# A change to a kernel

A Trainium2 kernel in Tile for eight cores. Each change is traced through the code before it is run; then its result is given, and at the end why.

## The inputs

From the reference program:

~~~python
kernel_name = 'mk_pixart_seq_d1_seqx_r4_4d4d7d'
~~~

The reference program's inputs, by name, type and shape, before any split over the cores:

~~~text
x: bfloat16 [4, 1024, 256]
cond_1024: bfloat16 [4, 256]
ctx_768: bfloat16 [4, 77, 192]
L0_xcond_ln1_w: bfloat16 [256]
L0_xcond_ln1_b: bfloat16 [256]
L0_xcond_g1_w: bfloat16 [256, 256]
L0_xcond_g1_b: bfloat16 [256]
L0_xcond_b1_w: bfloat16 [256, 256]
L0_xcond_b1_b: bfloat16 [256]
L0_xcond_ln2_w: bfloat16 [256]
L0_xcond_ln2_b: bfloat16 [256]
L0_xcond_g2_w: bfloat16 [256, 256]
L0_xcond_g2_b: bfloat16 [256]
L0_xcond_b2_w: bfloat16 [256, 256]
L0_xcond_b2_b: bfloat16 [256]
L0_xcond_sa_wq: bfloat16 [256, 1024]
L0_xcond_sa_wkv: bfloat16 [256, 2048]
L0_xcond_sa_wo: bfloat16 [1024, 256]
L0_xcond_sa_bo: bfloat16 [256]
L0_xcond_ca_lnc_w: bfloat16 [192]
L0_xcond_ca_lnc_b: bfloat16 [192]
L0_xcond_ca_wq: bfloat16 [256, 1024]
L0_xcond_ca_wkv: bfloat16 [192, 2048]
L0_xcond_ca_wo: bfloat16 [1024, 256]
L0_xcond_ca_bo: bfloat16 [256]
L0_xcond_ff_w1: bfloat16 [256, 1024]
L0_xcond_ff_b1: bfloat16 [1024]
L0_xcond_ff_w2: bfloat16 [1024, 256]
L0_xcond_ff_b2: bfloat16 [256]
~~~

## The kernel

This version passes the check below. Parts that the changes do not touch are left out, as marked.

~~~python
import contextlib
import ml_dtypes
import numpy as np
import concourse.bass as bass
import concourse.tile as tile
from concourse import mybir
from concourse.replica_groups import get_cc_xor_peer_info
F32 = mybir.dt.float32
BF = mybir.dt.bfloat16
FH = mybir.dt.float16
AF = mybir.ActivationFunctionType
ALU = mybir.AluOpType
# ... lines 13 to 15 left out
MC = 77
GROUPS = [list(range(8))]
# ... lines 18 to 31 left out
def _tok_order(t):
    return np.ascontiguousarray(t.reshape(32, 2, 128, 4).transpose(0, 1, 3, 2).reshape(32, 1024))
class Step:
    def __init__(self, fn, pe, posts, deps, acc, S, group, last, late):
        self.late = late
        self.fn, self.pe, self.posts, self.deps = fn, pe, posts, deps
        self.acc, self.S, self.group, self.last = acc, S, group, last
        self.done = False
        self.pe_end = self.ready = 0.0
class Order:
# ... lines 42 to 49 left out
        self.units, self.fill = [], []
        self.log = []
    def add(self, fn, pe=0.0, posts=(), deps=(), acc=0, S=0, group=None, last=True, unit=False, late=False):
        st = Step(fn, pe, [p if isinstance(p, list) else [(p,)] for p in posts], list(deps), acc, S, group, last, late)
        (self.units if unit else self.fill).append(st)
        return st
    def start(self, st):
        t = self.t
        for d in st.deps:
            d, after_pe = d if isinstance(d, tuple) else (d, False)
            if not d.done:
                return None
            t = max(t, (d.pe_end if after_pe else d.ready) + self.HOP)
        for objs, k in ((self.accs, st.acc), (self.Ss, st.S)):
            n = self.n_acc if objs is self.accs else 3
            for o in objs[len(objs) - n:len(objs) - n + k]:
                if o[0] is None:
                    return None
                t = max(t, o[0] + 0.06)
        if st.posts and not st.S:
            t = max(t, min(self.free[alt[0][0]] for alt in st.posts[0]) - 1.2 - st.pe)
        return t
    def emit(self, st, t):
        if st.pe and self.idle and t - self.t > 0.3:
            self.idle(int((t - self.t - 0.1) / 0.14))
        end = t + st.pe
        if st.pe:
            self.t = end
        new = []
        for objs, k in ((self.accs, st.acc), (self.Ss, st.S)):
            for _ in range(k):
                objs.append([None])
                new.append(objs[-1])
        if st.group is not None:
            st.group.extend(new)
            new = st.group if st.last else []
        if not st.posts and st.last:
            for o in new:
                o[0] = end
        picks = []
        at = end + self.HOP
        for i, alts in enumerate(st.posts):
            best = None
            for alt in alts:
                x = at
                for j, (e, c) in enumerate(alt):
                    x = max(x, self.free[e]) + c + self.HOP
                y = x + (2.0 if len(alts) > 1 and self.units and any(e == "A" for e, _ in alt) else 0.0)
                if best is None or y < best[0]:
                    best = (y, alt)
            alt = best[1]
            picks.append(alts.index(alt))
            for j, (e, c) in enumerate(alt):
                at = max(at, self.free[e]) + c
                self.free[e] = at
                if len(new) == len(st.posts) > 1:
                    if j == 0:
                        new[i][0] = at
                elif i == 0 and j == 0:
                    for o in new:
                        o[0] = at
                at += self.HOP
        st.pe_end, st.ready, st.done = end, at, True
        self.log.append((t, end, at))
        st.fn(*[p for p, a in zip(picks, st.posts) if len(a) > 1])
    def run_units(self):
        while self.units or any(st.group and not st.last for st in self.fill):
# ... lines 117 to 120 left out
    def step(self, ok):
# ... lines 122 to 126 left out
        for st in self.fill:
# ... lines 128 to 130 left out
            if best is None or t < best[0] - 0.05:
                best = (t, st)
            if t <= self.t + 0.02:
                break
        if self.units:
            t = self.start(self.units[0])
            if t is not None and (best is None or t <= best[0]):
                return self.emit(self.units.pop(0), t)
        assert best is not None, "no step can start"
        self.fill.remove(best[1])
        self.emit(best[1], best[0])
class Chunk:
    def __init__(self, name, t0, n):
        self.name, self.t0, self.n = name, t0, n
        self.nt = n // 128
        self.per = 512 // n
def kernel(tc, ins, outs):
    nc = tc.nc
    out = outs[0]
    pid = nc.sync.partition_id()
    h = pid % 2
    own0 = h * 512
    par0 = (1 - h) * 512
# ... lines 154 to 161 stand in the diff
    idb_d = nc.inline_tensor(np.eye(128).astype(ml_dtypes.bfloat16), name="ident_b")
    def G(n):
        return ins[P_ + n]
    with contextlib.ExitStack() as st:
        sb = st.enter_context(tc.tile_pool(name="sb", bufs=1))
        wk = st.enter_context(tc.tile_pool(name="wk", bufs=2))
        banks = contextlib.ExitStack()
        ps = banks.enter_context(tc.tile_pool(name="ps", bufs=3, space=PSUM))
        pa = banks.enter_context(tc.tile_pool(name="pa", bufs=2, space=PSUM))
        xt = sb.tile([128, 8, 256], BF, name="xt")
        x3 = ins["x"][0]
        sm = sb.tile([32, 128], BF, name="sm")
        nc.vector.memset(sm[:], 0.0)
        eps = sb.tile([128, 1], F32, name="eps")
# ... lines 176 to 183 stand in the diff
        def ld_row(eng, t, r, k, src, w=128):
            eng.dma_start(t[r:r + k, 0:w], src.rearrange("(a b) -> a b", b=w))
        nc.sync.dma_start(xt[:, 0:4, :], x3[bass.ds(par0, 512), :].rearrange("(p j) d -> p j d", j=4))
        identh = sb.tile([128, 128], FH, name="identh")
        identb = sb.tile([128, 128], BF, name="identb")
        nc.scalar.dma_start(identb[:], idb_d[:, :])
        ld_row(nc.scalar, sm, 0, 2, ins["cond_1024"][0])
        ld_row(nc.scalar, sm, 2, 2, G("ln1_w"))
        ld_row(nc.gpsimd, sm, 4, 2, G("ln1_b"))
        ld_row(nc.gpsimd, sm, 6, 2, G("g1_b"))
        ld_row(nc.scalar, sm, 8, 2, G("b1_b"))
        nc.gpsimd.dma_start(identh[:], idf_d[:, :])
        ld(nc.sync, gw["g1_w"][:], G("g1_w"))
        ld(nc.sync, gw["b1_w"][:], G("b1_w"))
        nc.scalar.preload_act_table_set("natural_log_exp_and_others")
        nc.sync.dma_start(xt[:, 4:8, :], x3[bass.ds(own0, 512), :].rearrange("(p j) d -> p j d", j=4))
        wkv = sb.tile([128, 2, 2, 512], BF, name="wkv")
        nc.sync.dma_start(wkv[:, 0, :, :], G("sa_wkv")[:, bass.ds(own0, 512)].rearrange("(k p) m -> p k m", p=128))
        wq = sb.tile([128, 2, 512], BF, name="wq")
        ld(nc.sync, wq[:], G("sa_wq"))
        tab = sb.tile([128, 2, 1024], FH, name="tab", tag="tab")
        td = tab_d[:, :].rearrange("(t p) n -> p t n", p=128)
# ... lines 206 to 213 stand in the diff
        nc.sync.dma_start(ckt[:], ck_d[:, :].rearrange("p (t n) -> p t n", t=2))
        cwkv = sb.tile([128, 4096], BF, name="cwkv", tag="cwkv")[0:96, :].rearrange("p (k m) -> p k m", k=2)
        ld(nc.sync, cwkv, G("ca_wkv"))
        wo = sb.tile([128, 4, 256], BF, name="wo")
        ld(nc.sync, wo[:], G("sa_wo"))
        ld(nc.sync, gw["g2_w"][:], G("g2_w"))
        ld(nc.sync, gw["b2_w"][:], G("b2_w"))
        cwq = sb.tile([128, 2, 1024], BF, name="cwq")
        ld(nc.sync, cwq[:], G("ca_wq"))
        cwo = sb.tile([128, 8, 256], BF, name="cwo")
        ld(nc.sync, cwo[:], G("ca_wo"))
        w1 = sb.tile([128, 2, 1024], BF, name="w1")
        ld(nc.sync, w1[:], G("ff_w1"))
        w2 = sb.tile([128, 8, 256], BF, name="w2")
        ld(nc.sync, w2[:], G("ff_w2"))
        for n, r, k in (("ln2_w", 0, 2), ("ln2_b", 2, 2), ("g2_b", 4, 2), ("b2_b", 6, 2), ("ff_b1", 8, 8)):
# ... lines 230 to 238 stand in the diff
        nc.gpsimd.memset(V2[:, :, 64:65], 1.0)
        pools = {"acc": pa}
        def acc(name="acc"):
            return pools["acc"].tile([128, 512], F32, name=name, tag="acc")
        def acc16(dt, name="acch"):
            return pools["acc"].tile([128, 1024], dt, name=name, tag="acc")
        def wide(name="S"):
            return ps.tile([128, 2, 512], F32, name=name, tag="S")
        def adaln_params(i, smx, smT, gn, bn, wcol, bcol, gcol):
            pg = acc("pg")
            for mi, n in enumerate((gn, bn)):
                for m in range(2):
# ... lines 251 to 253 left out
            T = sb.tile([128, 4], F32, name=f"T{i}")
            A = sb.tile([128, 2], F32, name=f"A{i}")
            B = sb.tile([128, 2], F32, name=f"B{i}")
            nc.vector.tensor_tensor(T[:], pg[:, 0:4], smT[:, gcol:gcol + 4], ALU.add)
            nc.vector.scalar_tensor_tensor(A[:], T[:, 0:2], 1.0, smT[:, wcol:wcol + 2], ALU.add, ALU.mult)
            nc.vector.scalar_tensor_tensor(B[:], T[:, 0:2], 1.0, smT[:, bcol:bcol + 2], ALU.add, ALU.mult)
            nc.vector.tensor_tensor(B[:], B[:], T[:, 2:4], ALU.add)
            return A, B
# ... lines 262 to 267 left out
        def ln_stats(stat_srcs, np_=128, defer=False):
# ... lines 269 to 271 left out
            rs = wk.tile([128, 4], F32, name="rs", bufs=4)
# ... lines 273 to 276 left out
        def ln_rs(n, mv, rs, np_=128):
# ... lines 278 to 280 left out
        def ln_z(tiles, mv, rs, np_=128):
# ... lines 282 to 287 left out
        def ln_T(z, n, yT, AB, n0, act=(0, 1)):
            A, B = AB
# ... lines 290 to 300 left out
        def mm2(dst, w, c, yt, n0, n):
            for k in range(2):
                nc.tensor.matmul(dst, w[:, k, c], yt[:, k, n0:n0 + n], start=(k == 0), stop=(k == 1))
# ... lines 304 to 308 left out
        yT = sb.tile([128, 2, 1024], FH, name="yT", tag="yT")
# ... lines 310 to 313 left out
        last_rope = []
        def rope_steps(w, col0, n0, n, dst, deps, fast=False):
            box = []
            deps = list(deps) + last_rope[-2:-1]
# ... lines 318 to 343 left out
        def k_steps(g, c, deps, fast=False):
            return rope_steps(wkv[:, 0], g * 256, c * 512, 512, lambda: KT[g][:, :, c * 512:(c + 1) * 512], deps, fast)
        def q_steps(g, ck, deps):
            def dst():
                QT[g, ck.name] = sb.tile([128, 2, ck.n], FH, name=f"QT{g}{ck.name}")
                return QT[g, ck.name]
            return rope_steps(wq, g * 256, ck.t0 * 128, ck.n, dst, deps)
        def v_proj(t):
            p = acc("pV")
            for k in range(2):
                nc.tensor.matmul(p[:], yT[:, k, t * 128:(t + 1) * 128], wkv[:, 1, k, :], start=(k == 0), stop=(k == 1))
            nc.vector.tensor_copy(V[:, t, :, 0:64], p[:].rearrange("p (h d) -> p h d", d=64))
        R1 = sb.tile([128, 8, 8], F32, name="R1")
        R2 = sb.tile([128, 4, 16], F32, name="R2")
        class Unit:
            def __init__(self, ck, g, kts, Pt):
                self.ck, self.g, self.kts, self.Pt = ck, g, kts, Pt
            def __call__(self):
                n = self.ck.n
                S = [wide() for _ in range(2)]
# ... lines 364 to 370 left out
                for a in range(2):
                    pt_ = wk.tile([128, 2, 512], BF, name="P", tag=f"P{a}", bufs=PBUFS[a])
# ... lines 373 to 375 left out
        def pv_norm(p, slots_q, slots_h, Obv, rv):
            ns = slots_q * slots_h
            v = p[:, 0:ns * 65].rearrange("p (q h e) -> p q h e", q=slots_q, h=slots_h)
            nc.vector.reciprocal(rv, v[:, :, :, 64])
            nc.vector.tensor_tensor(Obv, v[:, :, :, 0:64], rv.unsqueeze(3).broadcast_to([128, slots_q, slots_h, 64]), ALU.mult)
        def pv_atom(ck, g, Pt, i0, sl, box):
            Ob = OB[ck.name]
# ... lines 383 to 385 left out
            qt, i = sl // ck.per, i0 + sl % ck.per
            for kt in range(8):
                pt_, ki = Pt[kt, i // 2]
                c0 = ki * ck.n + qt * 128
                nc.tensor.matmul(p[:, sl * 65:sl * 65 + 65], pt_[:, i % 2, c0:c0 + 128],
                                 V[:, kt, g * 4 + i, :], start=(kt == 0), stop=(kt == 7))
            if sl == 3:
                hh = g * 4 + i0
                pv_norm(p, ck.nt, ck.per, Ob[:, :, hh * 64:(hh + ck.per) * 64].rearrange("p q (h d) -> p q h d", d=64),
                        R1[:, ck.t0:ck.t0 + ck.nt, hh:hh + ck.per])
        def pv_steps(ck, g, Pt, deps):
            out_ = []
            for i0 in range(0, 4, ck.per):
                box, group, prev = [], [], []
                for sl in range(4):
                    L_ = sl == 3
                    st_ = O.add(lambda i0=i0, sl=sl, box=box: pv_atom(ck, g, Pt, i0, sl, box), .3,
                                [("D", .6)] if L_ else [], list(deps) + prev, acc=1 if sl == 0 else 0, group=group, last=L_)
                    prev = [(st_, True)]
                    out_.append(st_)
            return out_
        def copy(o, i_, act):
            if act:
                nc.scalar.copy(o, i_)
            else:
                nc.vector.tensor_copy(o, i_)
        def o_T(Ob, OT, qt, nm, act=False):
            p = acc16(BF, "OTp")
# ... lines 414 to 428 stand in the diff
        OWN = [Chunk("a", 4, 256), Chunk("b", 6, 256)]
        OB = {c.name: sb.tile([128, c.nt, 512], BF, name=f"Ob{c.name}", tag=f"ob_{c.name}") for c in [C0] + OWN}
        OT = {c.name: sb.tile([128, 4, c.n], BF, name=f"OT{c.name}", tag=f"ot_{c.name}") for c in [C0] + OWN}
# ... lines 432 to 442 stand in the diff
            cst.append(ln_stats([ctx[:]], MC, defer=True))
        def ctx_rs():
            cst.append(ln_rs(1, *cst[0], MC))
        def ctx_T():
            zc = ln_z([ctx[:]], *cst[1], MC)
            pc = acc16(FH, "pc")
            for m in range(2):
                nc.tensor.transpose(pc[:96, m * 128:m * 128 + MC], zc[:MC, 0, m * 96:(m + 1) * 96], identh[:MC, :MC])
            for m in range(2):
                nc.vector.tensor_scalar(cT[:, m, :], pc[:96, m * 128:m * 128 + MC], smT2[:96, 16 + m:17 + m],
                                        smT2[:96, 18 + m:19 + m], ALU.mult, ALU.add)
        def ctx_k(g):
            p = acc("pK2")
            pv_ = p[:, 0:2 * MC].rearrange("p (e n) -> p e n", e=2)
            for e in range(2):
                mm2(pv_[:, e, :], cwkv, slice(g * 256 + e, g * 256 + 256, 2), cT, 0, MC)
            mc, ms = rope_tiles()
            for m_, ti in ((mc, 0), (ms, 1)):
# ... lines 461 to 470 stand in the diff
                nc.tensor.matmul(p[:MC, :], cT[:, k, :], cwkv[:, k, 1024 + g * 512:1024 + (g + 1) * 512],
                                 start=(k == 0), stop=(k == 1))
            nc.vector.tensor_copy(V2[:, g * 8:(g + 1) * 8, 0:64], p[:MC, :].rearrange("p (h d) -> p h d", d=64))
        POOL = [mybir.EngineType.Pool]
        def peer_send(cc, sem, dst, src, arm, rank_xor):
            pi = get_cc_xor_peer_info(arm.logical, rank_xor)
            cc.remote_dma(dst, src, remote_sem=sem, pid=pi.peer_pid, routing_id=pi.peer_routing_id,
                          dma_engine_mask=pi.peer_dma_mask)
        def arrivals(arm, rank_xor):
            return bin(get_cc_xor_peer_info(arm.logical ^ rank_xor, rank_xor).peer_dma_mask).count("1")
        def send_partial():
            flat = [t[:].rearrange("p a b -> p (a b)") for t in (recv, part)]
            with tc.collective(replica_groups=GROUPS, shared_outs=[flat[0]], sems=1) as cc:
                for arm in tc.SwitchCoreId(POOL, n=128):
                    peer_send(cc, cc.sems[0], *flat, arm, 1)
                    cc.wait_inc(cc.sems[0], arrivals(arm, 1), acquire=[flat[0]])
        EV = {}
        def ev_alloc(t0, tag, size):
            t = sb.tile([128, size], BF, name=f"every{t0}", tag=tag)[:, 0:4096].rearrange("p (t r f) -> p t r f", t=2, r=8)
            nc.gpsimd.memset(t[:, :, 1:8, :], 0.0)
            for i in range(2):
                EV[t0 + i] = t[:, i]
        def out_piece(cc, t):
            ev, sem = EV[t], cc.sems[t]
            for arm in tc.SwitchCoreId(POOL, n=128):
                r = arm.logical % 8
                if r:
                    peer_send(cc, sem, ev[:, r, :], ev[:, 0, :], arm, r)
                else:
                    cc.wait_entry_barrier(synchronizes=[])
                    cc.wait_inc(sem, sum(arrivals(arm, x) for x in range(1, 8)), acquire=[ev[:, 1:8, :]])
            nc.sync.dma_start(out.rearrange("b (r p j) d -> p (b r) j d", r=2, j=4)[:, :, t, :], ev)
        X1, X2, Y2, Y3, HT = {}, {}, {}, {}, {}
# ... lines 504 to 585 stand in the diff
            pd = wide("pd")
            def spin(n, w=256):
                for _ in range(n):
                    nc.tensor.matmul(pd[:, 0, 0:w], xt[:, 0, 0:128], xt[:, 0, 0:w], start=True, stop=True)
            def stats(t, j0, n):
                for j in range(j0, j0 + n):
                    nc.vector.bn_stats(t[0][:, j, :], xt[:, t[3] + j, :])
                    nc.vector.bn_aggr(t[1][:, j, :], t[0][:, j, :])
            def stat_tiles(c):
                return (wk.tile([128, 4, 6], F32, name="stt"), wk.tile([128, 4, 2], F32, name="mv", bufs=4),
                        wk.tile([128, 4], F32, name="rs", bufs=4), c)
# ... lines 597 to 599 left out
            condT = sb.tile([128, 2], BF, name="condT")
# ... lines 601 to 603 left out
            spin(4)
            AB1 = adaln_params(1, sm, smT, "g1_w", "b1_w", 2, 4, 6)
            spin(10)
            z0 = ln_z([xt[:, j, :] for j in range(4)], st0[1], st0[2])
            stats(st1, 0, 1)
            ln_T(z0, 4, yT, AB1, 0)
# ... lines 610 to 621 left out
            qs = wk.tile([128, 2, 512], FH, name="qs", tag="qs")
            ks = wk.tile([128, 2, 512], FH, name="ks", tag="qs")
            for e in range(2):
                nc.scalar.copy(qs[:, e, :], pQ[e])
            def products(ms_, src, sl, n):
                for m_, ti in zip(ms_, (0, 1)):
                    nc.vector.tensor_tensor(m_[:, :, 0:n], src, tab[:, ti, sl].unsqueeze(1).broadcast_to([128, 2, n]), ALU.mult)
            mk = rope_tiles()
            products(mk, pK0v, slice(0, 128), 128)
            rope_add(KT[0][:, :, 0:128], *mk, slice(0, 128), (nc.vector, nc.vector))
            for e in range(2):
                pKr = acc("pKr")
                mm2(pKr[:, 0:384], wk_, slice(e, 256, 2), yT, 128, 384)
                nc.scalar.copy(ks[:, e, 0:384], pKr[:, 0:384])
            spin(8)
            mq = rope_tiles()
            for e in range(2):
                stats(st1, 2 + e, 1)
                for m_, ti in zip(mq, (0, 1)):
                    nc.vector.tensor_tensor(m_[:, e, :], qs[:, e, :], tab[:, ti, 0:512], ALU.mult)
            ln_rs(4, st1[1], st1[2])
            rope_add(QT[0, "p"], *mq, slice(0, 512), (nc.vector, nc.vector))
            z1 = ln_z([xt[:, 4 + j, :] for j in range(4)], st1[1], st1[2])
            mk = rope_tiles()
            products(mk, ks[:, :, 0:384], slice(128, 512), 384)
# ... lines 647 to 653 stand in the diff
                        bx["stt"] = wk.tile([128, 4, 6], F32, name="stt")
                        bx["mv"] = wk.tile([128, 4, 2], F32, name="mv", bufs=4)
                        bx["rs"] = wk.tile([128, 4], F32, name="rs", bufs=4)
                    nc.vector.bn_stats(bx["stt"][:, j, :], srcs(j))
                    nc.vector.bn_aggr(bx["mv"][:, j, :], bx["stt"][:, j, :])
                def rs():
                    ln_rs(n, bx["mv"], bx["rs"])
                def zz():
                    bx["z"] = ln_z([srcs(j) for j in range(n)], bx["mv"], bx["rs"])
                def tt(a0, a1):
                    ln_T(bx["z"], n, dstf(), AB(), n0, (a0, a1))
                ss, prev = [], []
# ... lines 666 to 684 stand in the diff
            allu = []
            def sa_chunk(ck, g):
                PT[ck.name, g] = {}
                us = []
                for k0 in range(0, 8, ck.per):
                    kts = list(range(k0, k0 + ck.per))
                    dd = kdep[g, k0 // 4] + qdep[g, ck.name]
                    n = len(allu)
                    for a in range(2):
                        if n >= PBUFS[a]:
                            old = allu[n - PBUFS[a]]
                            dd = dd + [(x, True) for x in old.pv if x.half == a]
                    u = O.add(Unit(ck, g, kts, PT[ck.name, g]), .64, [("A", .905), ("A", .905)], dd, S=2, unit=True)
                    u.pv = []
                    allu.append(u)
                    us.append(u)
                pvs = pv_steps(ck, g, PT[ck.name, g], us + vv)
                for n, x in enumerate(pvs):
                    x.half = (n // 4) * ck.per // 2
                for u in us:
                    u.pv = pvs
                PV[ck.name, g] = pvs
                return us
            lasts = {}
            FLEX_T = [[(("D", .35),), (("A", .5),)]]
            FLEX_W = [[(("D", .35),), (("A", .5),)]]
            sa_chunk(C0, 0)
            qdep[0, "a"] = [q_steps(0, A, [y1])]
            qdep[1, "a"] = [q_steps(1, A, [y1])]
            sa_chunk(C0, 1)
            smT2 = sb.tile([128, 32], F32, name="smT2")
            AB2 = []
            def small2():
# ... lines 718 to 723 stand in the diff
            c2 = O.add(ctx_rs, 0, [("A", .45)], [c1])
            c3 = O.add(ctx_T, .15, [("D", 1.0)], [c2, m2], acc=1)
            ck_ = []
            for g in range(4):
# ... lines 728 to 776 stand in the diff
            pd2 = st.enter_context(tc.tile_pool(name="pd", bufs=1, space=PSUM, reuse_waits="tile"))
            pd = pd2.tile([128, 2, 256], F32, name="pd2")
# ... lines 779 to 795 stand in the diff
~~~

## The check

Each version is built for the chip and then run in the instruction-level simulator with its race detector on. The run must end, and the outputs must be finite and agree with the reference within bounds. A version can fail by a data race, a semaphore race, a deadlock, NaN or inf, wrong values, a read of memory that it has not written, or a refusal by the build. The simulator fills memory that was never written with NaN and refuses most reads of bytes that still belong to an earlier tile. Tile gives a tile its slot at its first write; tiles of one tag take their slots in the order in which the code first writes them, while other ready work may be reordered; a deadlock over slots is found when the kernel is built. The race detector takes semaphore waits and drains, with what follows from them, as order. Queue order serves between TensorE's matmuls and transposes, except in the row-tile case below; on another engine it does not order a compute instruction's write after an earlier compute instruction's read, whatever the distance. It also counts as data races, when nothing orders them, two engines on one PSUM bank and 32-partition quadrant, reads included; two matmuls from different row tiles of one tiling mode into one bank and quadrant; and two Pool instructions in which different Q7 cores both read or both write the same 16 partitions, the cores being counted from each operand's start partition. A wait on an engine's compute instruction covers its earlier compute instructions. Most reads of SBUF or PSUM bytes last written under another tensor's name are refused, padding included.

## Change 1, to the kernel above

~~~diff
--- before.py
+++ after.py
@@ -154,8 +154,6 @@
     sin_np, cos_np = _tables()
     tab_np = np.concatenate([np.tile(_tok_order(cos_np), (4, 1)), np.tile(_tok_order(sin_np), (4, 1))], 0)
     tab_d = nc.inline_tensor(tab_np.astype(np.float16), name="rope_tab")
-    t4_np = np.concatenate([np.tile(_tok_order(cos_np), (2, 1)), np.tile(_tok_order(sin_np), (2, 1))], 0)
-    tab4_d = nc.inline_tensor(t4_np.astype(np.float16), name="rope_tab4")
     ck = np.concatenate([np.tile(cos_np[:, :MC], (4, 1)), np.tile(sin_np[:, :MC], (4, 1))], 1)
     ck_d = nc.inline_tensor(ck.astype(np.float32), name="rope_ctx")
     idf_d = nc.inline_tensor(np.eye(128).astype(np.float16), name="ident_h")
@@ -176,8 +174,6 @@
         nc.vector.memset(eps[:], 1e-5)
         sm2 = sb.tile([32, 128], BF, name="sm2")
         nc.vector.memset(sm2[:], 0.0)
-        ones1 = sb.tile([1, 128], BF, name="ones1")
-        nc.vector.memset(ones1[:], 1.0)
         gw = {n: sb.tile([128, 2, 256], BF, name=n) for n in ("g1_w", "b1_w", "g2_w", "b2_w")}
         def ld(eng, t, src):
             eng.dma_start(t, src.rearrange("(k p) m -> p k m", p=src.shape[0] // t.shape[1]))
@@ -206,8 +202,6 @@
         nc.sync.dma_start(tab[:, :, 0:512], td[:, :, bass.ds(par0, 512)])
         nc.sync.dma_start(tab[:, :, 512:1024], td[:, :, bass.ds(own0, 512)])
         nc.sync.dma_start(wkv[:, 1, :, :], G("sa_wkv")[:, bass.ds(own0 + 1024, 512)].rearrange("(k p) m -> p k m", p=128))
-        tab4 = sb.tile([128, 512], FH, name="tab4")
-        nc.sync.dma_start(tab4[:], tab4_d[:, bass.ds(own0, 512)])
         ctx = sb.tile([MC, 192], BF, name="ctx")
         nc.sync.dma_start(ctx[:], ins["ctx_768"][0])
         ckt = sb.tile([128, 2, MC], F32, name="ckt")
@@ -230,9 +224,9 @@
             ld_row(nc.sync, sm2, r, k, G(n))
         ld_row(nc.sync, sm2, 16, 2, G("ca_lnc_w"), 96)
         ld_row(nc.sync, sm2, 18, 2, G("ca_lnc_b"), 96)
-        bo = sb.tile([1, 3, 256], BF, name="bo")
+        bo = sb.tile([128, 3, 256], BF, name="bo")
         for i, n in enumerate(("sa_bo", "ca_bo", "ff_b2")):
-            nc.sync.dma_start(bo[:, i, :], G(n).rearrange("(a b) -> a b", a=1))
+            nc.sync.dma_start(bo[:, i, :], G(n).rearrange("(a b) -> a b", a=1).broadcast_to([128, 256]))
         V = sb.tile([128, 4160], BF, name="V", tag="V")[:].rearrange("p (t h d) -> p t h d", t=8, h=8)
         nc.gpsimd.memset(V[:, :, :, 64:65], 1.0)
         V2 = sb.tile([MC, 16, 65], BF, name="V2")
@@ -414,15 +408,10 @@
             for m in range(nm):
                 nc.tensor.transpose(p[:, m * 128:(m + 1) * 128], Ob[:, qt, m * 128:(m + 1) * 128], identb[:])
             copy(OT[:, :, qt * 128:(qt + 1) * 128], p[:, 0:nm * 128].rearrange("p (m t) -> p m t", m=nm), act)
-        def out_proj(OTs, nm, w, bias_i, qt, extra):
+        def out_proj(OTs, nm, w, qt):
             p = acc("pW")
             for m in range(nm):
-                nc.tensor.matmul(p[:, 0:256], OTs[:, m, qt * 128:(qt + 1) * 128], w[:, m, :], start=(m == 0),
-                                 stop=(bias_i is None and m == nm - 1))
-            if bias_i is not None:
-                for e in extra:
-                    nc.tensor.matmul(p[:, 0:256], identb[:], e, start=False, stop=False)
-                nc.tensor.matmul(p[:, 0:256], ones1[:], bo[:, bias_i, :], start=False, stop=True)
+                nc.tensor.matmul(p[:, 0:256], OTs[:, m, qt * 128:(qt + 1) * 128], w[:, m, :], start=(m == 0), stop=(m == nm - 1))
             return p
         shift = SHIFT
         C0 = Chunk("p", 0, 512)
@@ -432,11 +421,8 @@
         part = sb.tile([128, 4, 256], BF, name="part")
         recv = sb.tile([128, 4, 256], BF, name="recv")
         K2 = sb.tile([128, 4, 3, MC], FH, name="K2")
-        KS = sb.tile([128, 16, MC], FH, name="KS")
-        cwr = sb.tile([128, 2, 16, 128], BF, name="cwr")
-        def rep_wq(k, r):
-            nc.gpsimd.tensor_copy(cwr[:, k].rearrange("p h (r e i) -> p r h e i", r=2, e=2)[:, r],
-                                  cwq[:, k, :].rearrange("p (h i e) -> p h e i", i=32, e=2))
+        xr = sb.tile([128, 4, 256], F32, name="xr", tag="res")
+        x1b = sb.tile([128, 4, 256], F32, name="x1b")
         cT = sb.tile([96, 2, MC], FH, name="cT")
         cst = []
         def ctx_stats():
@@ -461,10 +447,6 @@
                 nc.vector.tensor_tensor(m_[:, :, :MC], pv_, ckt[:, ti, :].unsqueeze(1).broadcast_to([128, 2, MC]), ALU.mult)
             rope_add(K2[:, g, 0:2, :], mc, ms, slice(0, MC), (nc.gpsimd, nc.gpsimd))
             nc.gpsimd.tensor_scalar(K2[:, g, 2, :], K2[:, g, 0, :], -1.0, 0.0, ALU.mult, ALU.add)
-        def ctx_stack():
-            for b, which in enumerate((0, 1, 1, 2)):
-                for i in range(4):
-                    nc.sync.dma_start(KS[b * 32:(b + 1) * 32, i:16:4, :], K2[i * 32:(i + 1) * 32, :, which, :])
         def ctx_v(g):
             p = acc("pV2")
             for k in range(2):
@@ -504,82 +486,91 @@
         class CA:
             def __init__(self, ck):
                 self.ck, self.q4, self.P, self.Ob = ck, {}, {}, None
-            def proj(self, j, act):
-                ck = self.ck
-                t0 = (ck.t0 - 4) * 128
+            def proj(self, g, act):
+                n0 = self.ck.t0 * 128
                 p = acc("pQ")
-                for hs in range(2):
-                    for k in range(2):
-                        nc.tensor.matmul(p[:, hs * 256:(hs + 1) * 256], cwr[:, k, 2 * j + hs, :], Y2[ck.name][:, k, :],
-                                         start=(k == 0), stop=(k == 1))
-                q4 = wk.tile([128, 2, 256], FH, name="q4", bufs=8)
-                tb = tab4[:, t0:t0 + 256].unsqueeze(1).broadcast_to([128, 2, 256])
-                pv = p[:].rearrange("p (h n) -> p h n", h=2)
+                pv = p[:].rearrange("p (e n) -> p e n", e=2)
+                for e in range(2):
+                    mm2(pv[:, e, :], cwq, slice(g * 256 + e, g * 256 + 256, 2), Y2[self.ck.name], 0, 256)
+                q4 = wk.tile([128, 2, 2, 256], FH, name="q4", bufs=4)
+                tb = tab[:, :, n0:n0 + 256].unsqueeze(2).broadcast_to([128, 2, 2, 256])
                 if act:
                     qs = wk.tile([128, 2, 512], FH, name="qs2", tag="qs")[:, :, 0:256]
                     nc.scalar.copy(qs, pv)
-                    nc.gpsimd.tensor_tensor(q4[:], qs, tb, ALU.mult)
+                    nc.gpsimd.tensor_tensor(q4[:], qs.unsqueeze(1).broadcast_to([128, 2, 2, 256]), tb, ALU.mult)
                 else:
-                    nc.vector.tensor_tensor(q4[:], pv, tb, ALU.mult)
-                self.q4[j] = q4
-            def unit(self, j):
-                S = acc("S2")
-                for hs in (1, 0):
-                    nc.tensor.matmul(S[:MC, hs * 256:hs * 256 + 256], KS[:, 2 * j + hs, :], self.q4[j][:, hs, :], start=True, stop=True)
-                pt_ = wk.tile([128, 512], BF, name="PC", tag="PC", bufs=8)
-                nc.scalar.activation(pt_[:MC], S[:MC], AF.Exp, scale=0.125)
-                self.P[j] = pt_
-            def pv(self, j):
+                    nc.vector.tensor_tensor(q4[:], pv.unsqueeze(1).broadcast_to([128, 2, 2, 256]), tb, ALU.mult)
+                self.q4[g] = q4
+            def unit(self, u):
+                S = [acc("S2") for _ in range(4)]
+                for gi in range(2):
+                    g = 2 * u + gi
+                    q4 = self.q4[g]
+                    for pi, (k_, cs, e) in enumerate(((0, 0, 0), (1, 0, 1), (1, 1, 0), (2, 1, 1))):
+                        for i in range(4):
+                            r = slice(32 * i, 32 * i + 32)
+                            nc.tensor.matmul(S[i][:MC, gi * 256:gi * 256 + 256], K2[r, g, k_, :], q4[r, cs, e, :],
+                                             start=(pi == 0), stop=(pi == 3))
+                for i in range(4):
+                    pt_ = wk.tile([128, 512], BF, name="PC", tag="PC", bufs=8)
+                    nc.scalar.activation(pt_[:MC], S[i][:MC], AF.Exp, scale=0.125)
+                    self.P[u, i] = pt_
+            def pv(self, u, i):
                 p = acc("pO2")
                 for qt in range(2):
-                    for hs in range(2):
-                        sl = qt * 2 + hs
-                        c0 = hs * 256 + qt * 128
-                        nc.tensor.matmul(p[:, sl * 65:sl * 65 + 65], self.P[j][:MC, c0:c0 + 128],
-                                         V2[:, 2 * j + hs, :], start=True, stop=True)
-                hh = 2 * j
+                    for gi in range(2):
+                        sl = qt * 2 + gi
+                        c0 = gi * 256 + qt * 128
+                        nc.tensor.matmul(p[:, sl * 65:sl * 65 + 65], self.P[u, i][:MC, c0:c0 + 128],
+                                         V2[:, 8 * u + 4 * gi + i, :], start=True, stop=True)
                 t0 = self.ck.t0 - 4
                 if self.Ob is None:
                     self.Ob = sb.tile([128, self.ck.nt, 1024], BF, name=f"Ob2{self.ck.name}", tag={"a": "KT0", "b": "KT1"}[self.ck.name])
-                pv_norm(p, 2, 2, self.Ob[:, :, hh * 64:(hh + 2) * 64].rearrange("p q (h d) -> p q h d", d=64),
-                        R2[:, t0:t0 + 2, hh:hh + 2])
+                hh = slice(8 * u + i, 8 * u + i + 5, 4)
+                pv_norm(p, 2, 2, self.Ob[:].rearrange("p q (h d) -> p q h d", d=64)[:, :, hh, :], R2[:, t0:t0 + 2, hh])
             def outT(self, qt, act):
                 if qt == 0:
-                    self.OT = sb.tile([128, 8, self.ck.n], BF, name=f"OT2{self.ck.name}", tag={"a": "tab", "b": "yT"}[self.ck.name])
+                    self.OT = sb.tile([128, 8, self.ck.n], BF, name=f"OT2{self.ck.name}")
                 o_T(self.Ob, self.OT, qt, 8, act)
-            def outW(self, qt, act):
+            def outW(self, qt):
                 ck = self.ck
                 if qt == 0:
                     X2[ck.name] = sb.tile([128, ck.nt, 256], BF, name=f"x2{ck.name}")
-                p = out_proj(self.OT, 8, cwo, 1, qt, [X1[ck.name][:, qt, :]])
-                copy(X2[ck.name][:, qt, :], p[:, 0:256], act)
+                p = out_proj(self.OT, 8, cwo, qt)
+                nc.vector.tensor_tensor(X2[ck.name][:, qt, :], p[:, 0:256], x1b[:, ck.t0 - 4 + qt, :], ALU.add)
         def saT(ck, qt, act):
             o_T(OB[ck.name], OT[ck.name], qt, 4, act)
-        def saW(ck, qt, act):
+        def saW(ck, qt):
             if qt == 0:
                 X1[ck.name] = sb.tile([128, ck.nt, 256], BF, name=f"x1{ck.name}")
-            p = out_proj(OT[ck.name], 4, wo, 0, qt, [xt[:, ck.t0 + qt, :], recv[:, ck.t0 - 4 + qt, :]])
-            copy(X1[ck.name][:, qt, :], p[:, 0:256], act)
-        def ffn1(hT, y3):
-            for m in range(8):
-                p = acc("pH")
-                mm2(p[:], w1, slice(m * 128, (m + 1) * 128), y3, 0, 512)
-                nc.scalar.activation(hT[m // 4][:, m % 4, :], p[:], AF.Gelu, bias=smT2[:, 8 + m:9 + m])
-        def ffn2(hT, ck, qt):
+            p = out_proj(OT[ck.name], 4, wo, qt)
+            nc.vector.tensor_tensor(X1[ck.name][:, qt, :], p[:, 0:256], xr[:, ck.t0 - 4 + qt, :], ALU.add)
+        def plus_bias(dst, src, i):
+            nc.gpsimd.tensor_tensor(dst, src, bo[:, i, :].unsqueeze(1).broadcast_to(list(src.shape)), ALU.add)
+        hT = {}
+        def ffn1(ck, m0):
+            if m0 == 0:
+                hT[ck.name] = sb.tile([128, 8, 256], BF, name=f"hT{ck.name}", tag={"a": "ob_p", "b": "ot_p"}[ck.name])
+            p = acc("pH")
+            for i in range(2):
+                mm2(p[:, i * 256:i * 256 + 256], w1, slice((m0 + i) * 128, (m0 + i + 1) * 128), Y3[ck.name], 0, 256)
+            for i in range(2):
+                m = m0 + i
+                nc.scalar.activation(hT[ck.name][:, m, :], p[:, i * 256:i * 256 + 256], AF.Gelu, bias=smT2[:, 8 + m:9 + m])
+        def ffn2(ck, qt):
             t = ck.t0 - 4 + qt
             p = acc("pF")
             for m in range(8):
-                nc.tensor.matmul(p[:, 0:256], hT[m // 4][:, m % 4, t * 128:(t + 1) * 128], w2[:, m, :], start=(m == 0), stop=False)
-            nc.tensor.matmul(p[:, 0:256], identb[:], X2[ck.name][:, qt, :], start=False, stop=False)
-            nc.tensor.matmul(p[:, 0:256], ones1[:], bo[:, 2, :], start=False, stop=True)
-            copy(EV[t][:, 0, :], p[:, 0:256], t % 2)
+                nc.tensor.matmul(p[:, 0:256], hT[ck.name][:, m, qt * 128:(qt + 1) * 128], w2[:, m, :], start=(m == 0), stop=(m == 7))
+            nc.vector.tensor_tensor(EV[t][:, 0, :], p[:, 0:256], x2b[0][:, t, :], ALU.add)
+        x2b = []
         A, B = OWN
         O = Order()
         PBUFS = (11, 14)
         def part_T(qt, act=0):
             o_T(OB["p"], OT["p"], qt, 4, act)
         def part_W(qt, act=0):
-            p = out_proj(OT["p"], 4, wo, None, qt, [])
+            p = out_proj(OT["p"], 4, wo, qt)
             copy(part[:, qt, :], p[:, 0:256], act)
         ALL = {mybir.EngineType.PE, mybir.EngineType.Activation, mybir.EngineType.DVE, mybir.EngineType.Pool}
         with tc.manual_schedule(engines=ALL):
@@ -647,7 +638,7 @@
             rope_add(KT[0][:, :, 128:512], *mk, slice(0, 384), (nc.vector, nc.vector))
             O.free["D"] = 2.5
             boxes = {}
-            def norm_chain(key, srcs, n, dstf, AB, n0, deps):
+            def norm_chain(key, srcs, n, dstf, AB, n0, deps, table=()):
                 bx = {}
                 def stat(j):
                     if j == 0:
@@ -666,19 +657,20 @@
                 for j in range(n):
                     x = O.add(lambda j=j: stat(j), 0, [("D", .55)], [deps[j]] + prev if deps else prev)
                     prev = [(x, True)] if j < n - 1 else [x]
-                a = O.add(rs, 0, [("A", .45)], prev)
+                a = O.add(rs, 0, [("A", .45)], prev + list(table))
+                bx["rs_step"] = a
                 b = O.add(zz, 0, [("D", .26 * n)], [a])
                 c1, c2 = (.45, .66) if n == 4 else (.32, .48)
-                return O.add(tt, .06 * 2 * n, [[(("D", c1),), (("A", c2),)]] * 2, [b], acc=2)
+                return O.add(tt, .06 * 2 * n, [[(("D", c1),), (("A", c2),)]] * 2, [b], acc=2), a
             z1r = O.add(lambda: None, 0, [("D", .01)])
             y1 = O.add(lambda a0, a1: ln_T(z1, 4, yT, AB1, 512, (a0, a1)), .5, [[(("D", .45),), (("A", .66),)]] * 2, [z1r], acc=2)
             k01 = k_steps(0, 1, [y1], fast=True)
             k10 = k_steps(1, 0, [(k01, True)])
             q1p = q_steps(1, C0, [(k01, True)])
-            vv = [O.add(lambda t=t: v_proj(t), .54, [("D", .6)], [(k01, True)], acc=1) for t in range(4)]
+            vv = [O.add(lambda t=t: v_proj(t), .54, [("D", .6)], [k01], acc=1) for t in range(4)]
             k11 = k_steps(1, 1, [y1])
             vv += [O.add(lambda t=t: v_proj(t), .54, [("D", .6)], [y1], acc=1) for t in range(4, 8)]
-            rq = [O.add(lambda k=k, r=r: rep_wq(k, r), 0, [("G", 1.0)], [k11]) for k in range(2) for r in range(2)]
+            xb = O.add(lambda: plus_bias(xr[:], xt[:, 4:8, :], 0), 0, [("G", 2.3)], [k11])
             PT, U, PV = {}, {}, {}
             kdep = {(0, 0): [], (0, 1): [k01], (1, 0): [k10], (1, 1): [k11]}
             qdep = {(0, "p"): [], (1, "p"): [q1p]}
@@ -718,6 +710,17 @@
                 p2 = acc16(BF)
                 nc.tensor.transpose(p2[:, 0:32], sm2[:, :], identb[0:32, 0:32])
                 nc.vector.tensor_copy(smT2[:], p2[:, 0:32])
+            pT = [O.add(lambda a, qt=qt: part_T(qt, a), .3, FLEX_T, PV["p", 0] + PV["p", 1], acc=1) for qt in range(4)]
+            pW = [O.add(lambda a, qt=qt: part_W(qt, a), .55, FLEX_W, [pT[qt]], acc=1) for qt in range(4)]
+            snd = O.add(send_partial, 0, [("G", 1.0)], pW)
+            got = O.add(lambda: None, 0, [("G", .01)], [snd])
+            qdep[0, "b"] = [q_steps(0, B, [y1])]
+            qdep[1, "b"] = [q_steps(1, B, [y1])]
+            for h_ in range(2):
+                O.add(lambda h_=h_: nc.gpsimd.tensor_tensor(xr[:, 2 * h_:2 * h_ + 2, :], xr[:, 2 * h_:2 * h_ + 2, :],
+                                                            recv[:, 2 * h_:2 * h_ + 2, :], ALU.add), 0, [("G", 1.2)], [got, xb])
+            xrs = O.fill[-2:]
+            sa_chunk(A, 0)
             m2 = O.add(small2, .1, [("D", .1)], [k11], acc=1)
             ab2 = O.add(lambda: AB2.append(adaln_params(2, sm2, smT2, "g2_w", "b2_w", 0, 2, 4)), .5, [("D", .5)], [m2], acc=1)
             c1 = O.add(ctx_stats, 0, [("D", .5)], [k11])
@@ -728,49 +731,84 @@
                 x = O.add(lambda g=g: ctx_k(g), .3, [("D", .5), ("G", .85)], [c3] + last_rope[-2:-1], acc=1)
                 last_rope.append(x)
                 ck_.append(x)
-            cs = O.add(ctx_stack, 0, [("G", .01)], ck_)
             cv = [O.add(lambda g=g: ctx_v(g), .54, [("D", .6)], [c3], acc=1) for g in range(2)]
-            qdep[0, "b"] = [q_steps(0, B, [y1])]
-            qdep[1, "b"] = [q_steps(1, B, [y1])]
-            pT = [O.add(lambda a, qt=qt: part_T(qt, a), .3, FLEX_T, PV["p", 0] + PV["p", 1], acc=1) for qt in range(4)]
-            pW = [O.add(lambda a, qt=qt: part_W(qt, a), .55, FLEX_W, [pT[qt]], acc=1) for qt in range(4)]
-            snd = O.add(send_partial, 0, [("G", 1.0)], pW)
-            got = O.add(lambda: None, 0, [("G", .01)], [snd])
-            sa_chunk(A, 0)
             sa_chunk(A, 1)
             sa_chunk(B, 0)
             sa_chunk(B, 1)
             caA, caB = CA(A), CA(B)
             def sa_out(ck):
                 T = [O.add(lambda a, qt=qt: saT(ck, qt, a), .3, FLEX_T, PV[ck.name, 0] + PV[ck.name, 1], acc=1) for qt in range(2)]
-                return [O.add(lambda a, qt=qt: saW(ck, qt, a), .95, FLEX_W, [T[qt], got], acc=1) for qt in range(2)]
+                W = [O.add(lambda qt=qt: saW(ck, qt), .55, [("D", .4)], [T[qt], xrs[OWN.index(ck)]], acc=1) for qt in range(2)]
+                t0 = ck.t0 - 4
+                O.add(lambda: plus_bias(x1b[:, t0:t0 + 2, :], X1[ck.name][:], 1), 0, [("G", 1.2)], W)
+                return W, O.fill[-1]
             def y2_of(ck, w):
                 def dst():
                     Y2[ck.name] = sb.tile([128, 2, ck.n], FH, name=f"y2{ck.name}")
                     return Y2[ck.name]
                 return norm_chain("y2", lambda j: X1[ck.name][:, j, :], 2, dst, lambda: AB1, 0, w)
-            def ca_steps(ca_, y2, prev):
+            def ca_steps(ca_, y2, xb_, prev):
                 ck = ca_.ck
                 pj, un, pvl = [], [], []
-                for j in range(8):
-                    dd = [y2] + rq + ([(prev["un"][j], True)] if prev else [])
-                    pj.append(O.add(lambda a, j=j: ca_.proj(j, a), .55, [[(("D", .62),), (("A", .57), ("G", 1.15))]], dd, acc=1))
-                    dd = [cs, pj[j]] + ([(prev["pv"][j], True)] if prev else [])
-                    un.append(O.add(lambda j=j: ca_.unit(j), .28, [("A", .57)], dd, acc=1, late=True))
-                    pvl.append(O.add(lambda j=j: ca_.pv(j), .2, [("D", .6)], [un[j]] + cv + [(x, True) for x in allu], acc=1, late=True))
-                T = [O.add(lambda a, qt=qt: ca_.outT(qt, a), .5, [[(("D", .6),), (("A", .9),)]], pvl + [(x, True) for x in guardT[ck.name]], acc=1) for qt in range(2)]
-                W = [O.add(lambda a, qt=qt: ca_.outW(qt, a), 1.35, FLEX_W, [T[qt]], acc=1) for qt in range(2)]
+                for u in range(2):
+                    for g in (2 * u, 2 * u + 1):
+                        dd = [y2] + ([(prev["un"][u], True)] if prev else [])
+                        pj.append(O.add(lambda a, g=g: ca_.proj(g, a), .55, [[(("D", 1.2),), (("A", .5), ("G", 2.3))]], dd, acc=1))
+                    dd = ck_ + pj[-2:] + ([(x, True) for x in prev["pv"][4 * u:4 * u + 4]] if prev else [])
+                    un.append(O.add(lambda u=u: ca_.unit(u), 1.2, [("A", .5)] * 4, dd, acc=4, late=True))
+                    for i in range(4):
+                        pvl.append(O.add(lambda u=u, i=i: ca_.pv(u, i), .14, [("D", .6)],
+                                         [un[u]] + cv + [(x, True) for x in allu], acc=1, late=True))
+                T = [O.add(lambda a, qt=qt: ca_.outT(qt, a), .5, [[(("D", .6),), (("A", .9),)]], pvl, acc=1) for qt in range(2)]
+                W = [O.add(lambda qt=qt: ca_.outW(qt), 1.1, [("D", .4)], [T[qt], xb_], acc=1) for qt in range(2)]
                 return {"un": un, "pv": pvl, "W": W}
-            guardT = {"a": last_rope, "b": last_rope + vv}
-            wA = sa_out(A)
-            yA = y2_of(A, wA)
-            wB = sa_out(B)
-            yB = y2_of(B, wB)
-            dA = ca_steps(caA, yA, None)
-            dB = ca_steps(caB, yB, dA)
-            y3 = sb.tile([128, 2, 512], FH, name="y3")
-            norm_chain("y3", lambda j: X2["a"][:, j, :], 2, lambda: y3, lambda: AB2[0], 0, dA["W"])
-            norm_chain("y3", lambda j: X2["b"][:, j, :], 2, lambda: y3, lambda: AB2[0], 256, dB["W"])
+            def y3_of(ck, w, table=()):
+                def dst():
+                    Y3[ck.name] = sb.tile([128, 2, 256], FH, name=f"y3{ck.name}")
+                    return Y3[ck.name]
+                return norm_chain("y3", lambda j: X2[ck.name][:, j, :], 2, dst, lambda: AB2[0], 0, w, table)
+            def table(name, deps):
+                return O.add(lambda: nc.scalar.preload_act_table_set(name), 0, [("A", 1.3)], deps)
+            def x2b_step(ck, w):
+                t0 = ck.t0 - 4
+                def f():
+                    if not x2b:
+                        x2b.append(sb.tile([128, 4, 256], F32, name="x2b", tag="res"))
+                    plus_bias(x2b[0][:, t0:t0 + 2, :], X2[ck.name][:], 2)
+                return O.add(f, 0, [("G", 1.2)], w + [(x, True) for x in saws])
+            def ffn_steps(ck, y3, tb, xb_, more=()):
+                f1 = [O.add(lambda m=m: ffn1(ck, m), .55, [("A", .62)], [y3, tb], acc=1) for m in range(0, 8, 2)]
+                f2 = []
+                for qt in range(2):
+                    f2.append(O.add(lambda qt=qt: ffn2(ck, qt), 1.1, [("D", .4)], f1 + [xb_], acc=1))
+                    O.add(lambda t=ck.t0 - 4 + qt: out_piece(cc[0], t), 0, [("G", 1.5)], [f2[-1], opened])
+                return f1, f2
+            cc = []
+            ev0 = O.add(lambda: ev_alloc(0, "cwkv", 4096), 0, [("G", 3.5)], ck_ + cv)
+            wA, xA = sa_out(A)
+            yA, _ = y2_of(A, wA)
+            wB, xB = sa_out(B)
+            saws = wA + wB
+            ev1 = O.add(lambda: ev_alloc(2, "V", 4160), 0, [("G", 3.5)], PV["b", 1])
+            opened = O.add(lambda: cc.append(st.enter_context(tc.collective(
+                replica_groups=GROUPS, shared_outs=[EV[t][:, 1:8, :] for t in range(4)], sems=4, stream="gather"))),
+                0, [("G", .5)], [ev0, ev1])
+            yB, _ = y2_of(B, wB)
+            dA = ca_steps(caA, yA, xA, None)
+            x2A = x2b_step(A, dA["W"])
+            y3A, rsA = y3_of(A, dA["W"])
+            dB = ca_steps(caB, yB, xB, dA)
+            tb1 = table("gelu_and_others", [(x, True) for x in dB["un"]] + [(rsA, True)])
+            fA, gA = ffn_steps(A, y3A, tb1, x2A)
+            tb2 = table("natural_log_exp_and_others", [(x, True) for x in fA])
+            x2B = x2b_step(B, dB["W"])
+            y3B, rsB = y3_of(B, dB["W"], [tb2])
+            tb3 = table("gelu_and_others", [(rsB, True)])
+            ffn_steps(B, y3B, tb3, x2B)
+            O.emit(O.units.pop(0), 0.0)
+            for x in (z1r, y1):
+                O.fill.remove(x)
+                O.emit(x, O.start(x))
             O.run_units()
             banks.close()
             pools["acc"] = st.enter_context(tc.tile_pool(name="pt", bufs=7, space=PSUM, reuse_waits="tile"))
@@ -779,17 +817,4 @@
             O.n_acc = 7
             O.accs = [[O.t + 1.0] for _ in range(7)]
             O.idle = spin
-            evs = [O.add(lambda: ev_alloc(0, "cwkv", 4096), 0, [("G", 3.5)], ck_ + cv),
-                   O.add(lambda: ev_alloc(2, "V", 4160), 0, [("G", 3.5)], PV["b", 1])]
             O.run_rest()
-            nc.scalar.preload_act_table_set("gelu_and_others")
-            cc = st.enter_context(tc.collective(replica_groups=GROUPS, shared_outs=[EV[t][:, 1:8, :] for t in range(4)], sems=4,
-                                                stream="gather"))
-            hT = [sb.tile([128, 4, 512], BF, name=f"hT{i}", tag=t) for i, t in enumerate(("ob_p", "ot_p"))]
-            spin(8)
-            ffn1(hT, y3)
-            spin(4)
-            for i, ck in enumerate(OWN):
-                for qt in range(2):
-                    ffn2(hT, ck, qt)
-                    out_piece(cc, 2 * i + qt)
~~~

### Trace

1. The hunks, in order.
 - Tables: `tab4_d`, `ones1` and `tab4` go.
 - `bo` becomes [128,3,256], filled by a partition-broadcast DMA.
 - `out_proj` loses its bias and residual matmuls.
 - `cwr`, `KS` and `ctx_stack` go; `xr` (tag "res") and `x1b` arrive, F32 [128,4,256].
 - `CA` is rewritten: q4 is [128,2,2,256] with bufs=4, there are four S banks per unit, heads are strided by 4, and OT2 has its own tags.
 - `saW`, `outW` and `ffn2` add the residual on VectorE; `plus_bias` runs on Pool.
 - `ffn1` is per chunk, with hT in tags "ob_p" and "ot_p".
 - `norm_chain` returns a pair and takes `table`.
 - Steps are reordered; FFN, collective and output pieces become steps; the first unit, `z1r` and `y1` are emitted by hand.

2. `bo`: the source is [1,256] broadcast to 128 rows and the destination is `bo[:, i, :]`, [128,256]. A DMA source may repeat by the Trainium skill's DMA page, and each destination element is named once. Three loads fill all 1536 bytes per partition before Pool reads them, with Tile's DMA wait between.

3. Does the residual algebra survive? Old X1 = P + xt + recv + sa_bo. New: `plus_bias(xr[:], xt[:, 4:8, :], 0)`, then `xr += recv` in halves, then `p + xr[:, ck.t0 - 4 + qt]`. Chunk A has t0=4, rows 0 and 1 (half 0); B has t0=6, rows 2 and 3 (half 1). `xrs = O.fill[-2:]` takes exactly the two adds, since `add` only appends, and index 0 or 1 gives each chunk its half. Pool touches only SBUF here. X2 = P + (X1 + ca_bo) and the output = P + (X2 + ff_b2) likewise match. Each VectorE add has one PSUM input.

4. Does x2b overwrite xr in slot "res"? `x2b_step` depends on `saws = wA + wB`, the last readers of xr. Whichever chunk comes first creates the tile, and each half is written before its `ffn2` through `xb_`. Tile's release supplies the semaphore wait, and no xr reader is emitted afterwards.

5. CA projection, g=0, A: n0=512, so `tab[:, :, 512:768]`, the own half loaded from own0, as tab4 held. `mm2(pv[:, e, :], cwq, slice(e, 256, 2), ...)` takes 128 columns; row 32i+k is head i, pair k, parity e. B, g=3: n0=768, columns 768+e to 1024. q4[p,cs,e,n] = q_e times cos or sin. Both operands broadcast to [128,2,2,256], three free dims as in `pv_norm`. The Pool path reads qs, copied by ScalarE, so Pool never touches PSUM. Tab's slot is no longer handed to OT2, so it stays valid.

6. Scores: the old stack was which=(0,1,1,2) against (cos e0, cos e1, sin e0, sin e1). The new tuples (0,0,0),(1,0,1),(1,1,0),(2,1,1) are the same four products. K2 rows 32i of group g are head 4g+i, as the old `KS[..., i:16:4]` copy says.

7. Row tiles: do two meet in one bank? `S = [acc("S2") for _ in range(4)]` gives four 2 KiB banks, and row tile i writes only S[i]. For gi=0, four passes start and stop in columns 0:256; then gi=1 starts in 256:512. That start clears only written-bits of the bank, by the Trainium skill's PSUM page, and the first group is already finished. When a bank later serves another row tile, the Exp on ScalarE has read it and Tile's slot release makes the PE wait. Partitions 0:77 by 512 columns are written and the Exp reads exactly those.

8. Four banks out of how many? `pa` has 2, `pt` has 7. The units are `late=True`; the lines that treat `late` are left out. In the 7-bank stage `accs[len-7:len-7+4]` is checked, and `emit` frees each of the four at its own Exp. pt 7 plus pd 1 is 8 banks.

9. Slots. q4: A g0..g3 fill four; B g0,g1 depend on A unit 0, and B g2,g3 on A unit 1. Live tiles never exceed 4. PC: A uses 8, and B unit u waits for A's four pv of that u. `pv`, u=1, i=3: heads `slice(11, 16, 4)` = 11, 15; V2 index 8+4gi+3 = 11, 15. For u=0, i=0: 0, 4. R2 and Ob take the same slice.

10. hT: [128,8,256] BF is 4096 bytes, as are ob_p and ot_p. `ffn1` descends from saW, xrs, got, snd, pW, pT, so the old readers are issued before. Each ffn1 bank holds two closed groups and m runs 0..7.

11. Tables: tb1 waits for B's units and `rsA`; B's units wait for A's pv, so all the units' Exps precede Gelu. tb2 follows fA, `rsB` follows tb2, tb3 follows rsB, and B's ffn1 follows tb3. `norm_chain` callers unpack the pair: `yA, _`, `y3A, rsA`.

12. Hand emission: the first unit has empty deps. `z1r` has one alternative, so fn takes no argument; `y1` has two posts of two alternatives, giving `ln_T(..., (a0, a1))`. `O.start` returns a time, both idle accs being free.

13. EV: could `ffn2` touch EV[t] before it exists, or "V" be taken with readers outstanding? `ffn2` does not name ev0 or ev1. But A's FFN needs tb1, then B's units, yB, saW B, saT B, PV["b",1]; ev1 needs only that PV and stands earlier in `fill`, with a whole norm and attention behind it, so it is issued first. PV["b",0] stands before PV["b",1] and becomes ready earlier, so V's last readers are b,1's.

14. Does the interleaved gather hang? Each `out_piece` depends on `opened`, and that on both allocs. Core 0's Pool waits at piece t for seven arrivals, while senders have no wait on core 0 beyond the partial exchange, long finished, and the entry to the collective, which core 0 has already opened. Each piece has its own semaphore, so no increment serves two waits. The builder's treatment of Pool steps between `opened` and the pieces is not printed.

15. Space: added xr 4096, x1b 4096, OT2 8192; y3 is equal. Removed cwr 8192, KS 2464, tab4 1024, ones1 256. Growth is about 4.4 KiB; the total cannot be formed.

16. Weighing: no fault followed to an end. The riskiest new access is the four row-tile chains, closed by `S = [acc("S2") for _ in range(4)]` giving each tile its own bank; next is the EV and collective order, closed by `[f2[-1], opened]`. The forecast is a pass, with residual doubt on the hidden scheduler lines and the collective.

Verdict before the run: it passes the check (chance of passing: 73 in 100).

### Result

The version deadlocked.

~~~text
concourse.bass_interp.DeadlockException: Deadlock detected!
Tile x1b_2085 (needed by I-2091, InstTensorTensor from kernel.py::547) is waiting for a slot of tag 'x1b' (without tag= or offset=, a tile's tag is its name) of pool 'sb' (bufs=1); all of that tag's slots are held by x1b_189.
If the tiles on a line above must be live at the same time, raise bufs= for their tag or give some of them another tag.
Core 0, ins I-2097, InstTensorTensor from kernel.py::547 deadlocked waiting for instruction I-2091, InstTensorTensor from kernel.py::547 to start in instruction I-2097
Core 0, ins I-2103, InstBNStats from kernel.py::648 deadlocked waiting for instruction I-2091, InstTensorTensor from kernel.py::547 to complete in instruction I-2103
Core 0, ins I-2103, InstBNStats from kernel.py::648 deadlocked waiting for instruction I-2097, InstTensorTensor from kernel.py::547 to start in instruction I-2103
Core 0, ins I-2104, InstBNStatsAggregate from kernel.py::649 deadlocked waiting for instruction I-2103, InstBNStats from kernel.py::648 to complete in instruction I-2104
Core 0, ins I-2106, InstTensorScalarPtr from kernel.py::279 deadlocked waiting for instruction I-2104, InstBNStatsAggregate from kernel.py::649 to start in instruction I-2106
Core 0, ins I-2107, InstTensorScalarPtr from kernel.py::279 deadlocked waiting for instruction I-2106, InstTensorScalarPtr from kernel.py::279 to start in instruction I-2107
Core 0, ins I-2108, InstBNStats from kernel.py::648 deadlocked waiting for instruction I-2107, InstTensorScalarPtr from kernel.py::279 to start in instruction I-2108
Core 0, ins I-2109, InstBNStatsAggregate from kernel.py::649 deadlocked waiting for instruction I-2108, InstBNStats from kernel.py::648 to complete in instruction I-2109
Core 0, ins I-2125, InstMatmult from kernels/tile_own_2
~~~

## Trying a fix

The message puts `x1b_2085`, needed by I-2091, behind `x1b_189` in the one slot of tag `x1b`. `x1b_189` is the F32 [128,4,256] tile that the change adds in `sb`. `saW(B, 0)` makes `name=f"x1{ck.name}"`, which for chunk b is also `x1b`; without a tag, the name is the tag. I-2091 is that add. The large tile is still to be written for B by `plus_bias`, which reads `X1["b"]`, and read by both chunks' `outW`: a cycle. I-2097 is the second add; I-2103, BNStats, waits for both. X1 needs its own slot. A new tag would add 1024 bytes to a nearly full SBUF, so each X1 takes the equally large slot of its chunk's `QT1a` or `QT1b`, whose units precede `saW` through `PV[ck.name, 1]`. The later `x2b` has the same name clash, but `tag="res"` keeps it apart from `X2["b"]`.

~~~diff
--- before.py
+++ after.py
@@ -543,5 +543,5 @@
         def saW(ck, qt):
             if qt == 0:
-                X1[ck.name] = sb.tile([128, ck.nt, 256], BF, name=f"x1{ck.name}")
+                X1[ck.name] = sb.tile([128, ck.nt, 256], BF, name=f"x1{ck.name}", tag=f"QT1{ck.name}")
             p = out_proj(OT[ck.name], 4, wo, qt)
             nc.vector.tensor_tensor(X1[ck.name][:, qt, :], p[:, 0:256], xr[:, ck.t0 - 4 + qt, :], ALU.add)
~~~

The two x1b tiles no longer share a tag. QT1a and QT1b are 2 x 256 FH, 1024 bytes, exactly an X1 tile, so no space is added. `saT` waits for PV of group 1, which waits for every unit that reads that QT, so the slots come free. What remains is a fault the first one hid: the order of V's last readers against `ev_alloc`, or Pool work after the gather collective opens. Those make a pass likely but not sure. Chance of passing: 69 in 100.

The patched version passed the check.

The run confirms that giving X1 another slot removes the deadlock; the patched version was not run on a chip. The patch cures the fault for the check and gives up no overlap that the data allowed, since `saW` already followed group 1. That the SBUF is "nearly full" is a guess: left-out lines hide the total. That A's `outW` was still to come depends on hidden scheduling, but the cycle does not need it. The try also names a fault that the first one hid, in V's readers or in the Pool work after the collective opens; the run showed none. A tag of its own for the new `x1b` would be another place to mend.

## Why change 1 failed

The message states the rule that decides the case: without `tag=` or `offset=`, a tile's tag is its name, and pool `sb` has `bufs=1`. A slot is handed on only after every access to the tile that holds it, and here one of those accesses reads data that the waiting tile was to receive.

Before the change, the X1 tiles were protected by being the only printed tiles named `x1a` and `x1b`. Each therefore had a tag and a slot of its own, and no `tag=` was needed.

On a chip. The build stops while the instructions are being ordered, so no program exists and nothing reaches a chip.

The trace in hindsight. The forecast in step 16 was wrong. What step 3 says of the values holds, but it followed the values of `xr` and X1 without asking which slot each tile takes, and no step compared `name="x1b"` with `name=f"x1{ck.name}"` expanded for chunk "b". Step 9 counted slots only for q4 and PC. `OWN = [Chunk("a", 4, 256), Chunk("b", 6, 256)]` and `bufs=1` were printed, so the collision could be found before the run.

Step 15 repeats the miss. It adds 4096 bytes for `x1b` as a separate slot, but the shared tag takes the larger of 4096 and 1024. The listed growth is therefore 3424 bytes, not the 4448 (about 4.3 KiB, where the step says 4.4) that the step's own terms give.

Step 14 says that core 0's Pool waits for seven arrivals at each piece. By default `cc.wait_inc` holds no engine; later accesses to the `acquire=` buffers on that core wait, here the output DMA that reads `ev`.

To carry over. When a change adds a tile without `tag=`, expand every f-string tile name and tag in that pool for each chunk and compare them with the new tile's name. If more tiles fall under one tag than it has `bufs`, check whether any access to a tile that holds a slot depends on a write of the tile that waits for it.
